# A change to a kernel

A Trainium2 kernel in raw Bass. Each change is traced through the code before it is run; then its result is given, and at the end why.

## The inputs

From the reference program:

~~~python
kernel_name = 'mk_dlrm_tower_d1_rec_r8_594f99'
~~~

The reference program's inputs, by name, type and shape:

~~~text
dense_ctx: float32 [1024, 16]
ids: int32 [1024, 39]
tbl_0: float32 [125000, 16]
tbl_1: float32 [125000, 16]
tbl_2: float32 [1000, 16]
tbl_3: float32 [1250, 16]
tbl_4: float32 [125000, 16]
tbl_5: float32 [1250, 16]
tbl_6: float32 [12500, 16]
tbl_7: float32 [1000, 16]
tbl_8: float32 [125000, 16]
tbl_9: float32 [12500, 16]
tbl_10: float32 [125000, 16]
tbl_11: float32 [1250, 16]
tbl_12: float32 [1250, 16]
tbl_13: float32 [125000, 16]
tbl_14: float32 [1000, 16]
tbl_15: float32 [12500, 16]
tbl_16: float32 [1000, 16]
tbl_17: float32 [12500, 16]
tbl_18: float32 [12500, 16]
tbl_19: float32 [1000, 16]
tbl_20: float32 [1000, 16]
tbl_21: float32 [125000, 16]
tbl_22: float32 [12500, 16]
tbl_23: float32 [125000, 16]
tbl_24: float32 [12500, 16]
tbl_25: float32 [125000, 16]
tbl_26: float32 [1000, 16]
tbl_27: float32 [125000, 16]
tbl_28: float32 [1250, 16]
tbl_29: float32 [12500, 16]
tbl_30: float32 [12500, 16]
tbl_31: float32 [1000, 16]
tbl_32: float32 [1000, 16]
tbl_33: float32 [12500, 16]
tbl_34: float32 [1250, 16]
tbl_35: float32 [125000, 16]
tbl_36: float32 [1250, 16]
tbl_37: float32 [12500, 16]
tbl_38: float32 [1250, 16]
W_top1: float32 [272, 512]
b_top1: float32 [512]
W_top2: float32 [512, 256]
b_top2: float32 [256]
W_top3: float32 [256, 1]
L0_rec_W0: float32 [128, 1521]
L0_rec_W1: float32 [128, 4992]
~~~

## The kernel

This version passes the check below.

~~~python
from contextlib import ExitStack
import concourse.bass as bass
import numpy as np
from concourse import mybir
F32 = mybir.dt.float32
F32R = mybir.dt.float32r
BF16 = mybir.dt.bfloat16
I32 = mybir.dt.int32
ALU = mybir.AluOpType
ACT = mybir.ActivationFunctionType
B, FIELDS, D, H = 1024, 39, 16, 128
HID1, HID2 = 512, 256
P = 128
BANK = 512
TILES = B // P
COLS = P * D
SHIFTS = 3
CH = SHIFTS * FIELDS
NCH = -(-(FIELDS // 2 + 1) // SHIFTS)
UNITS = 2 * NCH
HALF = COLS // 2
GRP = P // D
QUARTERS = COLS // BANK
GROUPS = BANK // P
FE = FIELDS + 1
A_AT, E_AT = 0, CH
DT = BANK * 2 // P
KT1, MT1 = 3, HID1 // P
MT2 = HID2 // P
NS, NB, NP, NX = 3, 4, 4, 2
HIGH_LEAD = 2
OWN_LAG = 3
TURN_AFTER, A_AFTER = 8, 20
AFTER_A_UNIT = {"g0": "x1t0", "h1a": "z2", "h2": "h1b", "y": "h2"}
def beside_units():
    work = [("x1t0", 0, 2 * BANK)]
    for q in range(QUARTERS):
        if q + 1 < QUARTERS:
            work += [("ecols", q + 1, P), (f"x1t{q + 1}", 0, 2 * BANK)]
        work += [(f"g{q * GROUPS + g}", 0, 4 * GRP * FE) for g in range(GROUPS)]
    for f in range(FIELDS):
        work.append(("z2", f, 4 * P))
        if f == TURN_AFTER:
            work += [(f"turn{n}", 0, DT * P) for n in range(2)]
        if f == A_AFTER:
            work += [(f"a{q}", 0, BANK) for q in range(QUARTERS)]
    work += [("ecols", 0, P)]
    work += [(h, m, 4 * KT1 * P) for h in ("h1a", "h1b") for m in range(MT1 // 2)]
    work += [("h2", m, 4 * MT1 * P) for m in range(MT2)] + [("y", 0, 4 * MT2 * P)]
    total, at, u, least, units = sum(w for *_, w in work), 0, 0, {}, [[] for _ in range(UNITS)]
    for piece, n, w in work:
        u = max(u, (at + w // 2) * (UNITS - 1) // total, least.get(AFTER_A_UNIT.get(piece), -1) + 1)
        units[u].append((piece, n))
        least[piece] = u
        at += w
    return units
BESIDE = beside_units()
FIRST_TURN, FIRST_A = 9, 10
LAST_PIECE = {"h1a": MT1 // 2 - 1, "h1b": MT1 // 2 - 1, "h2": MT2 - 1}
PREPARE = ("turn0", "turn1", "a0", "a1", "a2", "a3")
def unit_of(piece, n=0):
    return next(u for u in range(UNITS) if (piece, n) in BESIDE[u])
def scalar_uses(previous, following):
    pieces = dict.fromkeys(piece for unit in BESIDE for piece, _ in unit if piece not in ("ecols", "z2"))
    return [x for x in pieces if (following if x in PREPARE else previous)]
FULL, FINAL = scalar_uses(True, True), scalar_uses(True, False)
assert len(PREPARE) % NS == 0 and len(FULL) % NS == 0 and len(FINAL) % NS == 0
class Step:
    def __init__(self, i, t, kind="full"):
        self.i, self.t = i, t
        self.layer0 = kind != "tail"
        self.previous = kind != "first"
        self.following = kind in ("first", "full")
        self.order = scalar_uses(self.previous, self.following)
        self.before = (len(PREPARE) if kind == "first" else
                       2 * len(PREPARE) + (TILES - 2) * len(FULL) + len(FINAL) if kind == "tail" else
                       i * (2 * len(FULL)) + (2 * len(PREPARE) + (t - 1) * len(FULL)))
    def tile(self, scale, plus):
        return self.i * (2 * scale) + (self.t * scale + plus)
    def beside(self, u):
        if not self.previous:
            return ([("turn0", 0), ("turn1", 0)] * (u == FIRST_TURN) + [(f"a{q}", 0) for q in range(QUARTERS)] *
                    (u == FIRST_A) + [("ecols", 0)] * (u == unit_of("ecols")))
        return [(piece, n) for piece, n in BESIDE[u]
                if (self.following if piece in PREPARE else self.layer0 if (piece, n) == ("ecols", 0) else True)]
    def split_at(self):
        return (unit_of("turn0") if self.previous else FIRST_TURN) - 3
    def count_before(self, use):
        order = FULL if self.layer0 else FINAL
        return self.before + (order.index(use) + 1 - len(order))
    def count(self, use):
        return self.before + (self.order.index(use) + 1)
def slot(s, u, tiles_on=0):
    return ((s.t + tiles_on) * UNITS + u) % NP
class Opening(Step):
    def __init__(self):
        super().__init__(0, -1, "first")
        self.before = 0
def steps(eng, opening, step):
    opening(Opening())
    step(Step(0, 0, "first"))
    with eng.Fori(0, TILES // 2 - 1) as j:
        step(Step(j, 1))
        step(Step(j + 1, 0))
    step(Step(TILES // 2 - 1, 1, "final"))
    step(Step(TILES // 2, 0, "tail"))
def cin_tower(nc, ids, tables, dense_t, w0_ij, w0_ji, w1_t, w_top1, w_top2, w_top3, b_top1, b_top2,
              pick, ident_bf, ident_f, own_rows, out):
    with ExitStack() as ctx:
        def sb(name, shape, dt=F32):
            return ctx.enter_context(nc.sbuf_tensor(name, shape, dt))
        def psum(name, shape):
            return ctx.enter_context(nc.psum_tensor(name, shape, F32))
        def sem(name):
            return ctx.enter_context(nc.semaphore(name))
        pick_sb = sb("pick_sb", [CH, CH + FE], BF16)
        idb = sb("idb", [P, P], BF16)
        idf = sb("idf", [P, P])
        own = sb("own", [P, GRP])
        w0h = sb("w0h", [CH, NCH, H], F32R)
        w0l = sb("w0l", [CH, NCH, H], F32R)
        w1_sb = sb("w1_sb", [H, FIELDS, H])
        wt1 = sb("wt1", [P, KT1, HID1])
        wt2 = sb("wt2", [P, MT1, HID2])
        wt3 = sb("wt3", [P, MT2, P])
        bt1 = sb("bt1", [P, MT1])
        bt2 = sb("bt2", [P, MT2])
        dense_sb = sb("dense_sb", [P, B])
        idx = [sb(f"idx{t}", [P, FIELDS], I32) for t in range(2)]
        emb = [sb(f"emb{t}", [P, FIELDS, D]) for t in range(2)]
        rest = sb("rest", [P, FIELDS, D])
        parts = sb("parts", [P, D, 3, FIELDS], BF16)
        emb_t = [sb(f"emb_t{t}", [CH, P, D], BF16) for t in range(2)]
        opa = [sb(f"opa{t}", [CH, COLS]) for t in range(2)]
        opb = [sb(f"opb{n}", [CH, HALF]) for n in range(NB)]
        prod = [sb(f"prod{n}", [CH, HALF]) for n in range(NP)]
        prod_h = [sb(f"prod_h{n}", [CH, HALF], F32R) for n in range(NP)]
        prod_l = [sb(f"prod_l{n}", [CH, HALF], F32R) for n in range(NP)]
        x1 = sb("x1", [H, COLS])
        x1t = [sb(f"x1t{n}", [P, GROUPS, H]) for n in range(2)]
        ediag = [sb(f"ediag{n}", [P, GROUPS, GRP, FE]) for n in range(2)]
        g_sb = sb("g_sb", [H, FE, P])
        z2 = sb("z2", [H, P])
        h1 = sb("h1", [P, MT1, P])
        h2 = sb("h2", [P, MT2, P])
        y = sb("y", [1, B])
        w0_raw = [prod[n][:, 0:NCH * H].rearrange("p (c h) -> p c h", c=NCH) for n in range(2)]
        w0s = x1[0:CH, 0:NCH * H].rearrange("p (c h) -> p c h", c=NCH)
        x1_ps = psum("x1_ps", [P, COLS])
        s_ps = [psum(f"s_ps{n}", [P, BANK]) for n in range(NS)]
        misc_ps = psum("misc_ps", [P, BANK])
        loads = sem("loads")
        pads_ready = sem("pads_ready")
        w0_sum = sem("w0_sum")
        w0_high = sem("w0_high")
        w0_ready = sem("w0_ready")
        idx_ready = [sem(f"idx_ready{t}") for t in range(2)]
        tile_begun = sem("tile_begun")
        gathered = [sem(f"gathered{t}") for t in range(2)]
        part0_ready = sem("part0_ready")
        rest_ready = sem("rest_ready")
        part1_ready = sem("part1_ready")
        part2_ready = sem("part2_ready")
        s_full = sem("s_full")
        s_drained = sem("s_drained")
        a_ready = sem("a_ready")
        b_ready = [sem(f"b_ready{n}") for n in range(NB)]
        multiplied = sem("multiplied")
        high_ready = sem("high_ready")
        low_ready = sem("low_ready")
        unit_done = sem("unit_done")
        x1_ready = sem("x1_ready")
        ecol_full = sem("ecol_full")
        ediag_ready = sem("ediag_ready")
        z2_full = sem("z2_full")
        z2_ready = sem("z2_ready")
        y_stored = sem("y_stored")
        LOADS = [(pick_sb[:, :], pick.bitcast(BF16)), (idb[:, :], ident_bf.bitcast(BF16)),
                 (w0_raw[0], w0_ij), (w0_raw[1], w0_ji),
                 (idf[:, :], ident_f), (own[:, :], own_rows), (w1_sb[:, :, :], w1_t),
                 (wt2[:, :, :], w_top2.rearrange("(k p) n -> p k n", p=P)),
                 (wt3[:, :, :], w_top3.rearrange("(k p) n -> p k n", p=P)),
                 (bt1[:, :], b_top1), (bt2[:, :], b_top2),
                 (wt1[:, 0:2, :], w_top1[0:2 * P].rearrange("(k p) n -> p k n", p=P)),
                 (wt1[0:D, 2, :], w_top1[2 * P:2 * P + D]), (dense_sb[0:D, :], dense_t)]
        PADDED = 2
        block = ctx.enter_context(nc.Block())
        @block.sync
        def _(sp):
            def opening(_):
                for n, (dst, src) in enumerate(LOADS):
                    if n == len(LOADS) - PADDED:
                        sp.wait_ge(pads_ready, 2)
                    sp.dma_start(dst, src).then_inc(loads, 16)
            def step(s):
                if not s.layer0:
                    return
                for u in range(UNITS):
                    c, half = divmod(u, 2)
                    slot = (s.t * UNITS + u) % NB
                    cols = slice(half * HALF, (half + 1) * HALF)
                    if u == 0:
                        sp.wait_ge(a_ready, s.tile(1, 1))
                    sp.wait_ge(multiplied, s.tile(UNITS, u + 1))
                    for k in range(SHIFTS):
                        shift = SHIFTS * c + k
                        sp.dma_start(opb[slot][k * FIELDS:(k + 1) * FIELDS, :],
                                     opa[s.t][shift:shift + FIELDS, cols]).then_inc(b_ready[slot], 16)
            steps(sp, opening, step)
            tail = Step(TILES // 2, 0, "tail")
            sp.wait_ge(s_drained, tail.count("y") + NS)
            sp.dma_start(out, y[:, :]).then_inc(y_stored, 16)
            sp.wait_ge(y_stored, 16)
        @block.gpsimd
        def _(pool):
            nc.gpsimd.dma_start(idx[0][:, :], ids[0]).then_inc(idx_ready[0], 16)
            with pool.Fori(0, TILES // 2) as j:
                for t in range(2):
                    pool.wait_ge(idx_ready[t], j * 16 + 16)
                    pool.wait_ge(rest_ready, j * 2 + (t + 1))
                    pool.sem_inc(tile_begun, 1)
                    for f in range(FIELDS):
                        nc.gpsimd.indirect_dma_start(emb[t][:, f, :], None, tables[f],
                                                     bass.IndirectOffsetOnAxis(idx[t][:, f:f + 1], 0)
                                                     ).then_inc(gathered[t], 16)
                        if f == FIELDS // 2:
                            pool.wait_ge(rest_ready, j * 2 + (t + 2))
                            pool.sem_inc(tile_begun, 1)
                            nc.gpsimd.dma_start(idx[1 - t][:, :], ids[bass.ds(j * 2 + (t + 1), 1)].rearrange(
                                "a p f -> (a p) f")).then_inc(idx_ready[1 - t], 16)
            pool.wait_ge(idx_ready[0], (TILES // 2 + 1) * 16)
        @block.tensor
        def _(pe):
            def ring(s, use):
                pe.wait_ge(s_drained, s.count(use))
                return s_ps[s.order.index(use) % NS]
            def await_drained(s, use):
                pe.wait_ge(s_drained, s.count(use) + NS)
            def turn(s, half):
                bank = ring(s, f"turn{half}")[:, :].bitcast(BF16)
                if half == 0:
                    for part in (part0_ready, part1_ready, part2_ready):
                        pe.wait_ge(part, s.tile(1, 2))
                for d in range(DT):
                    mm = nc.tensor.transpose(bank[0:CH, d * P:(d + 1) * P],
                                             parts[:, half * DT + d, :, :].rearrange("p a f -> p (a f)"), idb[:, :])
                mm.then_inc(s_full, 1)
            def quarter(t, q):
                return emb_t[t][:, :, :].rearrange("p b d -> p (b d)")[:, q * BANK:(q + 1) * BANK]
            def operand_a(s, q):
                if q == 0:
                    await_drained(s, "turn1")
                nc.tensor.matmul(ring(s, f"a{q}")[0:CH, :], pick_sb[:, A_AT:A_AT + CH], quarter(1 - s.t if s.t >= 0 else 0, q),
                                 start=True, stop=True).then_inc(s_full, 1)
            def unit(s, u):
                c, half = divmod(u, 2)
                pe.wait_ge(low_ready, s.tile(UNITS, u + 1))
                if c == 0:
                    pe.wait_ge(x1_ready, s.tile(NX, half + 1))
                n = slot(s, u)
                passes = ((w0h, prod_h[n]), (w0h, prod_l[n]), (w0l, prod_h[n]))
                for k, (w, x) in enumerate(passes):
                    for q in range(2):
                        mm = nc.tensor.matmul(x1_ps[:, half * HALF + q * BANK:half * HALF + (q + 1) * BANK],
                                              w[:, c, :], x[:, q * BANK:(q + 1) * BANK],
                                              start=(c == 0 and k == 0),
                                              stop=(c == NCH - 1 and k == len(passes) - 1))
                mm.then_inc(unit_done, 1)
            def ecols(s, q):
                t = s.t if q == 0 else 1 - s.t
                pe.wait_ge(ediag_ready, s.tile(QUARTERS, (q or QUARTERS) - QUARTERS + 1))
                if q == 0 and s.previous:
                    pe.wait_ge(z2_ready, s.tile(1, 0))
                for g in range(GROUPS):
                    mm = nc.tensor.matmul(misc_ps[:, g * FE:(g + 1) * FE], quarter(t, q)[:, g * P:(g + 1) * P],
                                          pick_sb[:, E_AT:E_AT + FE], start=True, stop=True)
                mm.then_inc(ecol_full, 1)
            def x1_turn(s, q):
                pe.wait_ge(x1_ready, s.tile(NX, q // 2 + 1))
                bank = ring(s, f"x1t{q}")
                for g in range(GROUPS):
                    at = (q * GROUPS + g) * P
                    mm = nc.tensor.transpose(bank[:, g * P:(g + 1) * P], x1[:, at:at + P], idf[:, :])
                mm.then_inc(s_full, 1)
            def interact(s, n):
                q, g = divmod(n, GROUPS)
                if g == 0:
                    await_drained(s, f"x1t{q}")
                    pe.wait_ge(ediag_ready, s.tile(QUARTERS, q - QUARTERS + 2))
                nc.tensor.matmul(ring(s, f"g{n}")[:, 0:GRP * FE], x1t[q % 2][:, g, :],
                                 ediag[q % 2][:, g, :, :].rearrange("p b f -> p (b f)"),
                                 start=True, stop=True).then_inc(s_full, 1)
            def layer1(s, f):
                if f == 0:
                    await_drained(s, f"g{QUARTERS * GROUPS - 1}")
                    pe.wait_ge(ediag_ready, s.tile(QUARTERS, 1))
                mm = nc.tensor.matmul(misc_ps[:, 0:P], w1_sb[:, f, :], g_sb[:, f, :],
                                      start=(f == 0), stop=(f == FIELDS - 1))
                if f == FIELDS - 1:
                    mm.then_inc(z2_full, 1)
            def dense_layer(s, use, w, rows, m, outs, first=0):
                if m == 0:
                    ring(s, use)
                at = (first + m) * P
                for k, x in enumerate(rows):
                    mm = nc.tensor.matmul(s_ps[s.order.index(use) % NS][:, m * P:(m + 1) * P], w[:, k, at:at + P], x,
                                          start=(k == 0), stop=(k == len(rows) - 1))
                if m == outs - 1:
                    mm.then_inc(s_full, 1)
            def beside(s, u):
                for piece, n in s.beside(u):
                    if piece == "ecols":
                        ecols(s, n)
                    elif piece == "z2":
                        layer1(s, n)
                    elif piece in ("h1a", "h1b"):
                        if (piece, n) == ("h1a", 0):
                            pe.wait_ge(z2_ready, s.tile(1, 0))
                        dense_layer(s, piece, wt1, (g_sb[:, FIELDS, :], z2[:, :],
                                                    dense_sb[:, bass.ds(s.tile(P, -P), P)]), n, MT1 // 2,
                                    MT1 // 2 * (piece == "h1b"))
                    elif piece == "h2":
                        if n == 0:
                            await_drained(s, "h1b")
                        dense_layer(s, "h2", wt2, [h1[:, k, :] for k in range(MT1)], n, MT2)
                    elif piece == "y":
                        await_drained(s, "h2")
                        dense_layer(s, "y", wt3, [h2[:, k, :] for k in range(MT2)], n, 1)
                    elif piece.startswith("x1t"):
                        x1_turn(s, int(piece[3:]))
                    elif piece.startswith("turn"):
                        turn(s, int(piece[4:]))
                    elif piece.startswith("a"):
                        operand_a(s, int(piece[1:]))
                    elif piece.startswith("g"):
                        interact(s, int(piece[1:]))
            def opening(s):
                pe.sem_inc(unit_done, NP)
                pe.wait_ge(loads, 16 * len(LOADS))
                turn(s, 0)
                turn(s, 1)
                for q in range(QUARTERS):
                    operand_a(s, q)
                pe.wait_ge(w0_ready, 1)
            def step(s):
                for u in range(UNITS):
                    if s.layer0:
                        unit(s, u)
                    beside(s, u)
            steps(pe, opening, step)
        @block.scalar
        def _(act):
            def full(s, use):
                act.wait_ge(s_full, s.count(use))
                return s_ps[s.order.index(use) % NS]
            def split(s, n):
                t = 1 - s.t if s.t >= 0 else 0
                if n == 0:
                    whole = s.i + s.t if s.t >= 0 else 0
                    act.wait_ge(gathered[t], whole * (16 * FIELDS) + 16 * FIELDS)
                else:
                    act.wait_ge(rest_ready, s.tile(1, 2 + 2))
                nc.scalar.copy(parts[:, :, n, :], (emb[t] if n == 0 else rest)[:, :, :].rearrange("p f d -> p d f")
                               ).then_inc((part0_ready, part1_ready)[n], 1)
            def turned(s, half):
                t = 1 - s.t if s.t >= 0 else 0
                bank = full(s, f"turn{half}")
                nc.scalar.copy(emb_t[t][:, :, half * DT:(half + 1) * DT].rearrange("p b d -> p d b"),
                               bank[:, :].bitcast(BF16)[0:CH, :].rearrange("p (d b) -> p d b", d=DT)
                               ).then_inc(s_drained, 1)
            def operand_a(s, q):
                t = 1 - s.t if s.t >= 0 else 0
                nc.scalar.copy(opa[t][:, q * BANK:(q + 1) * BANK], full(s, f"a{q}")[0:CH, :]).then_inc(s_drained, 1)
                if q == QUARTERS - 1:
                    act.drain().then_inc(a_ready, 1)
            def high(s, u, tiles_on=0):
                act.wait_ge(multiplied, s.tile(UNITS, tiles_on * UNITS + u + 1 + NB))
                act.wait_ge(unit_done, s.tile(UNITS, tiles_on * UNITS + u + 1))
                n = slot(s, u, tiles_on)
                nc.scalar.copy(prod_h[n][:, :], prod[n][:, :]).then_inc(high_ready, 1)
            def x1_out(s, half):
                act.wait_ge(unit_done, s.tile(UNITS, UNITS - 1 + half + NP))
                cols = slice(half * HALF, (half + 1) * HALF)
                nc.scalar.copy(x1[:, cols], x1_ps[:, cols]).then_inc(x1_ready, 1)
            def g_out(s, n):
                nc.scalar.copy(g_sb[:, :, n * GRP:(n + 1) * GRP].rearrange("p f b -> p b f"),
                               full(s, f"g{n}")[:, 0:GRP * FE].rearrange("p (b f) -> p b f", b=GRP)
                               ).then_inc(s_drained, 1)
            def relu(s, use, dst, bias, outs, first=0):
                bank = full(s, use)
                for m in range(outs):
                    a = nc.scalar.activation(dst[:, first + m, :], bank[:, m * P:(m + 1) * P], ACT.Relu,
                                             bias=bias[:, first + m:first + m + 1])
                a.then_inc(s_drained, 1)
            def beside(s, u):
                for use, n in s.beside(u):
                    if use == "z2" and n == FIELDS - 1:
                        act.wait_ge(z2_full, s.tile(1, 0))
                        nc.scalar.copy(z2[:, :], misc_ps[:, 0:P]).then_inc(z2_ready, 1)
                    if use not in s.order or n != LAST_PIECE.get(use, 0):
                        continue
                    if use.startswith("x1t"):
                        q = int(use[3:])
                        nc.scalar.copy(x1t[q % 2][:, :, :].rearrange("p g h -> p (g h)"), full(s, use)[:, :]
                                       ).then_inc(s_drained, 1)
                    elif use.startswith("g"):
                        g_out(s, int(use[1:]))
                    elif use.startswith("turn"):
                        turned(s, int(use[4:]))
                    elif use.startswith("a"):
                        operand_a(s, int(use[1:]))
                    elif use == "h1a":
                        relu(s, use, h1, bt1, MT1 // 2)
                    elif use == "h1b":
                        relu(s, use, h1, bt1, MT1 // 2, MT1 // 2)
                    elif use == "h2":
                        relu(s, use, h2, bt2, MT2)
                    elif use == "y":
                        nc.scalar.copy(y[:, bass.ds(s.tile(P, -P), P)], full(s, use)[0:1, 0:P]).then_inc(s_drained, 1)
            def opening(s):
                act.sem_inc(s_drained, NS)
                act.sem_inc(x1_ready, NX)
                split(s, 0)
                split(s, 1)
                act.wait_ge(w0_sum, 1)
                nc.scalar.copy(w0h[:, :, :], w0s).then_inc(w0_high, 1)
                for half in range(2):
                    turned(s, half)
                for q in range(QUARTERS):
                    operand_a(s, q)
                for u in range(HIGH_LEAD):
                    high(s, u, 1)
            def step(s):
                for u in range(UNITS):
                    if s.layer0 and u + HIGH_LEAD < UNITS:
                        high(s, u + HIGH_LEAD)
                    elif s.layer0 and s.following:
                        high(s, u + HIGH_LEAD - UNITS, 1)
                    if s.following and u == s.split_at():
                        split(s, 0)
                    if s.following and u == s.split_at() + 1:
                        split(s, 1)
                    beside(s, u)
                    if s.layer0 and u >= UNITS - 2:
                        x1_out(s, u - (UNITS - 2))
            steps(act, opening, step)
        @block.vector
        def _(dve):
            def split(s, n):
                if n == 0:
                    t = 1 - s.t if s.t >= 0 else 0
                    dve.wait_ge(part0_ready, s.tile(1, 2))
                    nc.vector.tensor_tensor(rest[:, :, :], emb[t][:, :, :],
                                            parts[:, :, 0, :].rearrange("p d f -> p f d"),
                                            ALU.subtract).then_inc(rest_ready, 1)
                else:
                    dve.wait_ge(part1_ready, s.tile(1, 2))
                    nc.vector.tensor_tensor(parts[:, :, 2, :], rest[:, :, :].rearrange("p f d -> p d f"),
                                            parts[:, :, 1, :], ALU.subtract).then_inc(part2_ready, 1)
            def multiply(s, u):
                half, n = u % 2, s.t * UNITS + u
                if s.previous or u >= NP:
                    dve.wait_ge(low_ready, s.tile(UNITS, u + 1 - NP))
                dve.wait_ge(b_ready[n % NB], s.i * (2 * UNITS // NB * 16 * SHIFTS) + (n // NB + 1) * 16 * SHIFTS)
                nc.vector.tensor_tensor(prod[n % NP][:, :], opa[s.t][:, half * HALF:(half + 1) * HALF],
                                        opb[n % NB][:, :], ALU.mult).then_inc(multiplied, 1)
            def low(s, u, tiles_on=0):
                at = tiles_on * UNITS + u
                dve.wait_ge(unit_done, s.tile(UNITS, at + 1))
                dve.wait_ge(high_ready, s.tile(UNITS, at + 1))
                n = slot(s, u, tiles_on)
                nc.vector.tensor_tensor(prod_l[n][:, :], prod[n][:, :], prod_h[n][:, :].bitcast(F32),
                                        ALU.subtract).then_inc(low_ready, 1)
            def own_blocks(s, q):
                dve.wait_ge(s_drained, (s.count(f"x1t{q}") if q >= 2 else
                                        s.count_before(f"g{QUARTERS * GROUPS - 1}")) + NS)
                dve.wait_ge(ecol_full, s.tile(QUARTERS, q - QUARTERS + 1))
                shape = [P, GROUPS, GRP, FIELDS]
                cols = misc_ps[:, 0:GROUPS * FE].rearrange("p (g f) -> p g f", g=GROUPS)[:, :, 0:FIELDS]
                nc.vector.tensor_tensor(ediag[q % 2][:, :, :, 0:FIELDS], cols.unsqueeze(2).to_broadcast(shape),
                                        own[:, :].unsqueeze(1).unsqueeze(3).to_broadcast(shape),
                                        ALU.mult).then_inc(ediag_ready, 1)
            def opening(s):
                dve.sem_inc(multiplied, NB)
                dve.sem_inc(rest_ready, 2)
                dve.sem_inc(ediag_ready, 1)
                nc.vector.memset(wt1[:, KT1 - 1, :], 0.0).then_inc(pads_ready, 1)
                nc.vector.memset(dense_sb[:, :], 0.0).then_inc(pads_ready, 1)
                dve.wait_ge(loads, 16 * len(LOADS))
                nc.vector.tensor_tensor(w0s, w0_raw[0], w0_raw[1], ALU.add).then_inc(w0_sum, 1)
                for n in range(2):
                    nc.vector.tensor_copy(ediag[n][:, :, :, FIELDS],
                                          own[:, :].unsqueeze(1).to_broadcast([P, GROUPS, GRP]))
                split(s, 0)
                split(s, 1)
                dve.wait_ge(w0_high, 1)
                nc.vector.tensor_tensor(w0l[:, :, :], w0s, w0h[:, :, :].bitcast(F32),
                                        ALU.subtract).then_inc(w0_ready, 1)
            def step(s):
                for u in range(UNITS):
                    if s.layer0:
                        multiply(s, u)
                    if u:
                        if s.layer0:
                            low(s, u - 1)
                    elif s.previous:
                        low(s, UNITS - 1, -1)
                    for q in range(QUARTERS):
                        if s.previous and u == (unit_of("ecols", q) + OWN_LAG if q else 0):
                            own_blocks(s, q)
                    if s.following and u == s.split_at() + HIGH_LEAD:
                        split(s, 0)
                    if s.following and u == s.split_at() + HIGH_LEAD + 1:
                        split(s, 1)
            steps(dve, opening, step)
def _constants():
    one = 0x3F80
    part_field = np.arange(CH) % FIELDS
    wanted = [np.arange(CH) % FIELDS, np.arange(FE)]
    pick = np.where(part_field[:, None] == np.concatenate(wanted)[None, :], one, 0).astype(np.uint16)
    own_rows = (np.arange(P)[:, None] // D == np.arange(GRP)[None, :]).astype(np.float32)
    return {"pick": pick, "ident_bf": np.where(np.eye(P) == 1, one, 0).astype(np.uint16),
            "ident_f": np.eye(P, dtype=np.float32), "own_rows": own_rows}
def _pair_weights(w0):
    w = w0.reshape(H, FIELDS, FIELDS)
    ij = np.zeros((CH, NCH, H), w0.dtype)
    ji = np.zeros((CH, NCH, H), w0.dtype)
    i = np.arange(FIELDS)
    for t in range(NCH):
        for k in range(SHIFTS):
            s = SHIFTS * t + k
            rows = slice(k * FIELDS, (k + 1) * FIELDS)
            j = (i + s) % FIELDS
            ij[rows, t] = w[:, i, j].T
            if 0 < s < FIELDS // 2:
                ji[rows, t] = w[:, j, i].T
    return ij, ji
def kernel(**inputs):
    import concourse.bacc as bacc
    from concourse.bass_utils import run_bass_kernel_spmd
    a = {k: np.ascontiguousarray(v) for k, v in inputs.items()}
    arrays = {"ids": np.pad(a["ids"], ((0, P), (0, 0))).reshape(TILES + 1, P, FIELDS)}
    arrays |= {f"tbl_{f}": a[f"tbl_{f}"] for f in range(FIELDS)}
    arrays["dense_t"] = np.ascontiguousarray(a["dense_ctx"].T)
    arrays["w0_ij"], arrays["w0_ji"] = _pair_weights(a["L0_rec_W0"])
    arrays["w1_t"] = np.ascontiguousarray(a["L0_rec_W1"].reshape(H, H, FIELDS).transpose(1, 2, 0))
    arrays |= {"w_top1": a["W_top1"], "w_top2": a["W_top2"], "w_top3": np.pad(a["W_top3"], ((0, 0), (0, P - 1))),
               "b_top1": np.ascontiguousarray(a["b_top1"].reshape(MT1, P).T),
               "b_top2": np.ascontiguousarray(a["b_top2"].reshape(MT2, P).T)}
    arrays |= _constants()
    nc = bacc.Bacc("TRN2", target_bir_lowering=False, num_devices=1)
    ap = {k: nc.dram_tensor(k, v.shape, mybir.dt.from_np(v.dtype), kind="ExternalInput").ap()
          for k, v in arrays.items()}
    out = nc.dram_tensor("score", (1, B), F32, kind="ExternalOutput").ap()
    tables = [ap.pop(f"tbl_{f}") for f in range(FIELDS)]
    cin_tower(nc, tables=tables, out=out, **ap)
    r = run_bass_kernel_spmd(nc, [arrays], core_ids=[0])
    return r.results[0]["score"].reshape(B, 1)
~~~

## The check

Each version is built for the chip and then run in the instruction-level simulator with its race detector on. The run must end, and the outputs must be finite and agree with the reference within bounds. A version can fail by a data race, a semaphore race, a deadlock, NaN or inf, wrong values, a read of memory that it has not written, or a refusal by the build. The simulator fills memory that was never written with NaN and refuses most reads of bytes that still belong to an earlier tile.

## Change 1, to the kernel above

~~~diff
--- before.py
+++ after.py
@@ -31,71 +31,93 @@
 HIGH_LEAD = 2
 OWN_LAG = 3
 TURN_AFTER, A_AFTER = 8, 20
-AFTER_A_UNIT = {"g0": "x1t0", "h1a": "z2", "h2": "h1b", "y": "h2"}
+AFTER_A_UNIT = {"g8": "x1t2", "h1a": "z2", "h2": "h1b", "y": "h2"}
+PREPARE = ("turn0", "turn1", "a0", "a1", "a2", "a3")
+LAST_PIECE = {"h1a": MT1 // 2 - 1, "h1b": MT1 // 2 - 1, "h2": MT2 - 1}
 def beside_units():
-    work = [("x1t0", 0, 2 * BANK)]
-    for q in range(QUARTERS):
-        if q + 1 < QUARTERS:
-            work += [("ecols", q + 1, P), (f"x1t{q + 1}", 0, 2 * BANK)]
-        work += [(f"g{q * GROUPS + g}", 0, 4 * GRP * FE) for g in range(GROUPS)]
+    def turn(q):
+        return [(f"x1t{q}", 0, 2 * BANK)]
+    def interact(q):
+        return [(f"g{q * GROUPS + g}", 0, 4 * GRP * FE) for g in range(GROUPS)]
+    def ecols(q):
+        return [("ecols", q, P)]
+    def dense(piece, outs, depth):
+        return [(piece, m, 4 * depth * P) for m in range(outs)]
+    work = turn(2) + ecols(3) + turn(3) + interact(2) + interact(3)
     for f in range(FIELDS):
         work.append(("z2", f, 4 * P))
         if f == TURN_AFTER:
             work += [(f"turn{n}", 0, DT * P) for n in range(2)]
         if f == A_AFTER:
             work += [(f"a{q}", 0, BANK) for q in range(QUARTERS)]
-    work += [("ecols", 0, P)]
-    work += [(h, m, 4 * KT1 * P) for h in ("h1a", "h1b") for m in range(MT1 // 2)]
-    work += [("h2", m, 4 * MT1 * P) for m in range(MT2)] + [("y", 0, 4 * MT2 * P)]
+    work += ecols(0) + dense("h1a", MT1 // 2, KT1) + dense("h1b", MT1 // 2, KT1) + turn(0)
+    work += dense("h2", MT2, MT1) + ecols(1) + turn(1) + dense("y", 1, MT2)
+    work += interact(0) + ecols(2) + interact(1)
     total, at, u, least, units = sum(w for *_, w in work), 0, 0, {}, [[] for _ in range(UNITS)]
     for piece, n, w in work:
-        u = max(u, (at + w // 2) * (UNITS - 1) // total, least.get(AFTER_A_UNIT.get(piece), -1) + 1)
+        u = max(u, (at + w // 2) * UNITS // total, least.get(AFTER_A_UNIT.get(piece), -1) + 1)
         units[u].append((piece, n))
         least[piece] = u
         at += w
     return units
-BESIDE = beside_units()
-FIRST_TURN, FIRST_A = 9, 10
-LAST_PIECE = {"h1a": MT1 // 2 - 1, "h1b": MT1 // 2 - 1, "h2": MT2 - 1}
-PREPARE = ("turn0", "turn1", "a0", "a1", "a2", "a3")
+def first_units():
+    units = [[] for _ in range(UNITS)]
+    for u, pieces in FIRST.items():
+        units[u] = pieces
+    return units
+FIRST = {8: [("ecols", 0), ("x1t0", 0)], 9: [("ecols", 1), ("x1t1", 0)],
+         10: [(f"g{n}", 0) for n in range(GROUPS)],
+         11: [(piece, 0) for piece in PREPARE] + [("ecols", 2)],
+         13: [(f"g{n}", 0) for n in range(GROUPS, 2 * GROUPS)]}
+BESIDE, BESIDE_FIRST = beside_units(), first_units()
+OF_THIS_TILE = (("x1t0", 0), ("x1t1", 0), ("ecols", 0), ("ecols", 1), ("ecols", 2)) + tuple(
+    (f"g{n}", 0) for n in range(2 * GROUPS))
 def unit_of(piece, n=0):
     return next(u for u in range(UNITS) if (piece, n) in BESIDE[u])
-def scalar_uses(previous, following):
-    pieces = dict.fromkeys(piece for unit in BESIDE for piece, _ in unit if piece not in ("ecols", "z2"))
-    return [x for x in pieces if (following if x in PREPARE else previous)]
-FULL, FINAL = scalar_uses(True, True), scalar_uses(True, False)
-assert len(PREPARE) % NS == 0 and len(FULL) % NS == 0 and len(FINAL) % NS == 0
 class Step:
     def __init__(self, i, t, kind="full"):
         self.i, self.t = i, t
         self.layer0 = kind != "tail"
         self.previous = kind != "first"
         self.following = kind in ("first", "full")
-        self.order = scalar_uses(self.previous, self.following)
-        self.before = (len(PREPARE) if kind == "first" else
-                       2 * len(PREPARE) + (TILES - 2) * len(FULL) + len(FINAL) if kind == "tail" else
-                       i * (2 * len(FULL)) + (2 * len(PREPARE) + (t - 1) * len(FULL)))
+        self.order = self.scalar_uses()
+        self.before = OPENING_USES if kind == "first" else (
+            OPENING_USES + FIRST_USES + (t - 1) * FULL_USES + i * (2 * FULL_USES) if kind != "tail" else
+            OPENING_USES + FIRST_USES + (TILES - 2) * FULL_USES + FINAL_USES)
+        self.first_slot = OPENING_USES if kind == "first" else OPENING_USES + FIRST_USES
+    def scalar_uses(self):
+        return list(dict.fromkeys(piece for u in range(UNITS) for piece, _ in self.beside(u)
+                                  if piece not in ("ecols", "z2")))
     def tile(self, scale, plus):
         return self.i * (2 * scale) + (self.t * scale + plus)
     def beside(self, u):
-        if not self.previous:
-            return ([("turn0", 0), ("turn1", 0)] * (u == FIRST_TURN) + [(f"a{q}", 0) for q in range(QUARTERS)] *
-                    (u == FIRST_A) + [("ecols", 0)] * (u == unit_of("ecols")))
-        return [(piece, n) for piece, n in BESIDE[u]
-                if (self.following if piece in PREPARE else self.layer0 if (piece, n) == ("ecols", 0) else True)]
+        return [(piece, n) for piece, n in (BESIDE if self.previous else BESIDE_FIRST)[u]
+                if (self.following if piece in PREPARE else
+                    self.layer0 if (piece, n) in OF_THIS_TILE else self.previous)]
+    def own_blocks_at(self, q):
+        return unit_of("ecols", q) + OWN_LAG + (UNITS if q == 3 else 0)
     def split_at(self):
-        return (unit_of("turn0") if self.previous else FIRST_TURN) - 3
+        return next(u for u in range(UNITS) if ("turn0", 0) in self.beside(u)) - 3
     def count_before(self, use):
-        order = FULL if self.layer0 else FINAL
-        return self.before + (order.index(use) + 1 - len(order))
+        return self.before + (FULL.index(use) + 1 - FULL_USES)
     def count(self, use):
         return self.before + (self.order.index(use) + 1)
+    def ring_slot(self, use):
+        return (self.first_slot + self.order.index(use)) % NS
 def slot(s, u, tiles_on=0):
     return ((s.t + tiles_on) * UNITS + u) % NP
 class Opening(Step):
     def __init__(self):
         super().__init__(0, -1, "first")
-        self.before = 0
+        self.order, self.before, self.first_slot = PREPARE, 0, 0
+OPENING_USES = len(PREPARE)
+FIRST_USES = FULL_USES = FINAL_USES = 0
+FULL = Step(0, 1).order
+FIRST_USES, FULL_USES, FINAL_USES = (len(Step(0, 0, "first").order), len(FULL), len(Step(0, 1, "final").order))
+assert FULL_USES % NS == 0 and FINAL_USES % NS == 0
+for use in ("g3", "g7"):
+    for step in (Step(0, 0, "first"), Step(0, 1, "final")):
+        assert step.order[::-1].index(use) >= FULL[::-1].index(use)
 def steps(eng, opening, step):
     opening(Opening())
     step(Step(0, 0, "first"))
@@ -196,7 +218,7 @@
                 if not s.layer0:
                     return
                 for u in range(UNITS):
-                    c, half = divmod(u, 2)
+                    half, c = divmod(u, NCH)
                     slot = (s.t * UNITS + u) % NB
                     cols = slice(half * HALF, (half + 1) * HALF)
                     if u == 0:
@@ -233,7 +255,7 @@
         def _(pe):
             def ring(s, use):
                 pe.wait_ge(s_drained, s.count(use))
-                return s_ps[s.order.index(use) % NS]
+                return s_ps[s.ring_slot(use)]
             def await_drained(s, use):
                 pe.wait_ge(s_drained, s.count(use) + NS)
             def turn(s, half):
@@ -253,7 +275,7 @@
                 nc.tensor.matmul(ring(s, f"a{q}")[0:CH, :], pick_sb[:, A_AT:A_AT + CH], quarter(1 - s.t if s.t >= 0 else 0, q),
                                  start=True, stop=True).then_inc(s_full, 1)
             def unit(s, u):
-                c, half = divmod(u, 2)
+                half, c = divmod(u, NCH)
                 pe.wait_ge(low_ready, s.tile(UNITS, u + 1))
                 if c == 0:
                     pe.wait_ge(x1_ready, s.tile(NX, half + 1))
@@ -267,16 +289,17 @@
                                               stop=(c == NCH - 1 and k == len(passes) - 1))
                 mm.then_inc(unit_done, 1)
             def ecols(s, q):
-                t = s.t if q == 0 else 1 - s.t
-                pe.wait_ge(ediag_ready, s.tile(QUARTERS, (q or QUARTERS) - QUARTERS + 1))
+                back = q == 3
+                pe.wait_ge(ediag_ready, s.tile(QUARTERS, q + 1 - QUARTERS * back))
                 if q == 0 and s.previous:
                     pe.wait_ge(z2_ready, s.tile(1, 0))
+                t = 1 - s.t if back else s.t
                 for g in range(GROUPS):
                     mm = nc.tensor.matmul(misc_ps[:, g * FE:(g + 1) * FE], quarter(t, q)[:, g * P:(g + 1) * P],
                                           pick_sb[:, E_AT:E_AT + FE], start=True, stop=True)
                 mm.then_inc(ecol_full, 1)
             def x1_turn(s, q):
-                pe.wait_ge(x1_ready, s.tile(NX, q // 2 + 1))
+                pe.wait_ge(x1_ready, s.tile(NX, NX + 1 if q < 2 else 2))
                 bank = ring(s, f"x1t{q}")
                 for g in range(GROUPS):
                     at = (q * GROUPS + g) * P
@@ -286,7 +309,7 @@
                 q, g = divmod(n, GROUPS)
                 if g == 0:
                     await_drained(s, f"x1t{q}")
-                    pe.wait_ge(ediag_ready, s.tile(QUARTERS, q - QUARTERS + 2))
+                    pe.wait_ge(ediag_ready, s.tile(QUARTERS, q + 2 - (QUARTERS if q >= 2 else 0)))
                 nc.tensor.matmul(ring(s, f"g{n}")[:, 0:GRP * FE], x1t[q % 2][:, g, :],
                                  ediag[q % 2][:, g, :, :].rearrange("p b f -> p (b f)"),
                                  start=True, stop=True).then_inc(s_full, 1)
@@ -303,7 +326,7 @@
                     ring(s, use)
                 at = (first + m) * P
                 for k, x in enumerate(rows):
-                    mm = nc.tensor.matmul(s_ps[s.order.index(use) % NS][:, m * P:(m + 1) * P], w[:, k, at:at + P], x,
+                    mm = nc.tensor.matmul(s_ps[s.ring_slot(use)][:, m * P:(m + 1) * P], w[:, k, at:at + P], x,
                                           start=(k == 0), stop=(k == len(rows) - 1))
                 if m == outs - 1:
                     mm.then_inc(s_full, 1)
@@ -352,7 +375,7 @@
         def _(act):
             def full(s, use):
                 act.wait_ge(s_full, s.count(use))
-                return s_ps[s.order.index(use) % NS]
+                return s_ps[s.ring_slot(use)]
             def split(s, n):
                 t = 1 - s.t if s.t >= 0 else 0
                 if n == 0:
@@ -379,7 +402,7 @@
                 n = slot(s, u, tiles_on)
                 nc.scalar.copy(prod_h[n][:, :], prod[n][:, :]).then_inc(high_ready, 1)
             def x1_out(s, half):
-                act.wait_ge(unit_done, s.tile(UNITS, UNITS - 1 + half + NP))
+                act.wait_ge(unit_done, s.tile(UNITS, (half + 1) * NCH + NP))
                 cols = slice(half * HALF, (half + 1) * HALF)
                 nc.scalar.copy(x1[:, cols], x1_ps[:, cols]).then_inc(x1_ready, 1)
             def g_out(s, n):
@@ -441,8 +464,8 @@
                     if s.following and u == s.split_at() + 1:
                         split(s, 1)
                     beside(s, u)
-                    if s.layer0 and u >= UNITS - 2:
-                        x1_out(s, u - (UNITS - 2))
+                    if s.layer0 and u % NCH == NCH - 1:
+                        x1_out(s, u // NCH)
             steps(act, opening, step)
         @block.vector
         def _(dve):
@@ -458,7 +481,7 @@
                     nc.vector.tensor_tensor(parts[:, :, 2, :], rest[:, :, :].rearrange("p f d -> p d f"),
                                             parts[:, :, 1, :], ALU.subtract).then_inc(part2_ready, 1)
             def multiply(s, u):
-                half, n = u % 2, s.t * UNITS + u
+                half, n = u // NCH, s.t * UNITS + u
                 if s.previous or u >= NP:
                     dve.wait_ge(low_ready, s.tile(UNITS, u + 1 - NP))
                 dve.wait_ge(b_ready[n % NB], s.i * (2 * UNITS // NB * 16 * SHIFTS) + (n // NB + 1) * 16 * SHIFTS)
@@ -471,10 +494,13 @@
                 n = slot(s, u, tiles_on)
                 nc.vector.tensor_tensor(prod_l[n][:, :], prod[n][:, :], prod_h[n][:, :].bitcast(F32),
                                         ALU.subtract).then_inc(low_ready, 1)
-            def own_blocks(s, q):
-                dve.wait_ge(s_drained, (s.count(f"x1t{q}") if q >= 2 else
-                                        s.count_before(f"g{QUARTERS * GROUPS - 1}")) + NS)
-                dve.wait_ge(ecol_full, s.tile(QUARTERS, q - QUARTERS + 1))
+            def own_blocks(s, q, back):
+                use = ("g11", "g15", "g3", "g7")[q]
+                if back:
+                    dve.wait_ge(s_drained, s.count_before(use) + NS)
+                elif use in s.order:
+                    dve.wait_ge(s_drained, s.count(use) + NS)
+                dve.wait_ge(ecol_full, s.tile(QUARTERS, q + 1 - QUARTERS * back))
                 shape = [P, GROUPS, GRP, FIELDS]
                 cols = misc_ps[:, 0:GROUPS * FE].rearrange("p (g f) -> p g f", g=GROUPS)[:, :, 0:FIELDS]
                 nc.vector.tensor_tensor(ediag[q % 2][:, :, :, 0:FIELDS], cols.unsqueeze(2).to_broadcast(shape),
@@ -506,8 +532,9 @@
                     elif s.previous:
                         low(s, UNITS - 1, -1)
                     for q in range(QUARTERS):
-                        if s.previous and u == (unit_of("ecols", q) + OWN_LAG if q else 0):
-                            own_blocks(s, q)
+                        back, at = divmod(s.own_blocks_at(q), UNITS)
+                        if u == at and (s.previous if back else s.layer0):
+                            own_blocks(s, q, back)
                     if s.following and u == s.split_at() + HIGH_LEAD:
                         split(s, 0)
                     if s.following and u == s.split_at() + HIGH_LEAD + 1:
~~~

### Trace

1. The hunks in the diff's order.
- Schedule tables: `beside_units` reordered, `first_units` added, `OF_THIS_TILE`; `Step` gets a new `order`, `before`, `first_slot`, `ring_slot`, `own_blocks_at`.
- SP, PE, DVE: unit index becomes `half, c = divmod(u, NCH)`, touching `opb`, `opa`, `x1_ps`.
- PE/ACT ring: `s_ps[s.ring_slot(use)]`.
- PE `ecols`, `x1_turn`, `interact`: new values on `ediag_ready`, `x1_ready`; `misc_ps`, `ediag`, `x1t`.
- ACT: `x1_out` after units 6 and 13.
- DVE: `own_blocks` with `back`, new guards and places.

2. The schedule. Total work is 60416, 14 units. Placement gives: 0: x1t2, ecols3, x1t3; 1: g8-g12; 2: g13-g15, z2 f=0; 3: z2 1-8; 4: turn0, turn1, z2 9-13; 5: z2 14-20, a0; 6: a1-a3, z2 21-26; 7: z2 27-34; 8: z2 35-38, ecols0; 9: h1a, h1b; 10: x1t0, h2; 11: ecols1, x1t1, y, g0; 12: g1-g3, ecols2, g4; 13: g5-g7. `FULL` has 30 uses, final 24, first 16, tail 14. 30 and 24 divide by 3. The g3/g7 asserts hold: reversed indices are 4 and 0 in `FULL`, 10 and 0 in first, 4 and 0 in final.

3. Do ring slots stay continuous, since 16 is not a multiple of 3? Opening uses 0-5 start at slot 0, first starts at 6, later steps at 22, and 22, 52, 202 and tail 226 are all 1 mod 3. `ring_slot` matches. SP's last wait is 226+14+3 = 243; increments are 3+6+16+180+24+14 = 243, with y last. `before` is now an int plus a loop expression; the earlier code put the expression on the left. Nothing printed shows the reflected addition refused; a small doubt remains.

4. x1. `x1_out` half 0 waits `unit_done` for 7+4 in the tile, which is units 0-6, exactly half 0. In tile T its `x1_ready` value is 2T+3, which `x1_turn` q<2 awaits. q>=2 in step T awaits 2T+2, half 1 of tile T-1. `unit` at c=0 awaits 2T+1 or 2T+2, the drain of the same half one tile back. Is x1 overwritten too early? Half 0 is rewritten only after unit 6 of the next tile, behind x1t0/x1t1 on PE; the Trainium skill's tensor engine page says matmuls start and complete in program order. Half 1 is rewritten after unit 13, behind x1t2/x1t3 of unit 0. `w0s` aliases x1: its readers precede `w0_ready`, awaited before any unit. Closed.

5. `x1_ps`: half 0 is banks 0-1, half 1 banks 2-3, so ACT draining one half does not meet PE writing the other. `start` at c=0 opens each bank's group, which then runs through seven units of one half. SP, DVE and PE all use the same (half, c), so weights and shifts agree.

6. `misc_ps`. Own block (T,q) raises `ediag_ready` to 4T+q+2. `ecols` q in 0..2 awaits 4T+q+1; q=3 in the next step awaits 4T'+0, where T'=T+1, which is own q2. z2 starts after 4T'+1, own q3. ecols0 follows z2 38 and waits `z2_ready`. Each writer follows the previous reader.

7. Own block places: q0 at 8+3=11; q1 at 11+3=14, so back=1, unit 0 of the next step; q2 at 15, unit 1; q3 at 17, unit 3. Does q1 landing in the next step deadlock? PE in unit 12 stops at ecols2 for 4T+3. DVE must pass `multiply(T+1,0)`: `b_ready` needs `a_ready`, whose a3 was in unit 6; SP needs the unit-10 multiply. `low(13)` needs `unit_done` 14(T+1), meaning unit 9 done, and high(13), which ACT issues at iteration 11 before its beside work. All are available, so own q1 runs. g4 then needs x1t1 drained (ACT 11) and g1 drained (ACT 12); high(T+1,0) needs unit 10 done. Closed.

8. First step. PE unit 9's ecols1 waits 2, from DVE iteration 11. That needs high(10) (ACT 8), units 0-6, and DVE split(0) at iteration 10, fed by ACT split(0) at iteration 8. ACT at 9 wants multiply(11) and unit 7, then `rest_ready` 4; DVE gives multiply(11), own q0, then waits part1. No circle. Unit 11 issues turns and a's before ecols2; ecols2 waits 3, which DVE gives at step 1 unit 0 once a3 is copied and opb loaded. Unit 9 is done, so low(13) passes. g7 needs g4 drained at ACT 13, where high needs unit 11 and the multiply of step 1 unit 1. That passes.

9. Step T units 0-3. PE unit 1 includes g12, awaiting own q3 at DVE unit 3. low(2) needs high(2) from ACT iteration 0 and unit 12 of the previous tile; own q3 needs ecols3 (PE unit 0) and g7 drained in the previous step. ACT iteration 1 waits multiply(3), then does split(0), which DVE awaits after own q3. DVE unit 4 gives multiply(4), then awaits part1 from ACT iteration 2. Closed.

10. `ediag` reuse. Prior readers of buffers for q0..q3 are g11, g15, g3, g7. Is `count_before` right for g15, now used with back although the assert covers only g3 and g7? In the tail: 226+10-30 = 206, while g15 in final is 202+10 = 212. The guard waits for 209 where 215 would be the drain of g15, so it is short by six. However, the same call waits `ecol_full` at 4*8+2-4 = 30, raised by ecols1 of tile 7 in unit 11 on PE, behind g15 in unit 2. PE completes in order, so g15's read has ended. For g3 in the tail: 226-4 = 222 = 202+20, exact. After first: g3 waits count 18 against a true 12, and 18 is a3, drained in unit 11.

11. Other reuse. `g_sb` columns of g0 are rewritten at unit 11, after h1a/h1b on PE in unit 9. `x1t[0]`: g8-g11 end in unit 1, x1t0 drains in unit 10; g0-g3 end in unit 12, x1t2 drains next step. `x1t[1]`: likewise g12-g15 by unit 2 and g4-g7 by unit 13. `emb_t[1-t]` is rewritten by turn0 in unit 4, after ecols3 in unit 0. `opa[1-t]` is rewritten from unit 5; ACT's high(7) has waited a multiply of this tile, behind all of the previous tile's multiplies and their DMA waits. `parts` at unit 1 follow the drained turns.

12. Tail: previous is true and layer0 false, so x1t2, ecols3, x1t3, g8-g15, z2, h1, h2, y remain; own q1, q2, q3 run, q0 does not. ecols3 reads `emb_t[1]`, tile 7's buffer. Complete.

13. Weighing: the riskiest access is own q1 writing `ediag[1]` in the tail behind the short `count_before("g15")`; `dve.wait_ge(ecol_full, s.tile(QUARTERS, q + 1 - QUARTERS * back))` closes it. No cycle or overlap was found, so a pass is forecast.

Verdict before the run: it passes the check (chance of passing: 88 in 100).

### Result

The version passed the check.

## Why change 1 passed

A near version deadlocked:

~~~text
DeadlockException: Deadlock detected!
simulate(): machine quiescent with 20 timeline(s) still parked — deadlock:
  Core 0: ACT waits for DVE, DVE waits for SP, SP waits for ACT.
  The program has branches, so an instruction said to be still to come may never run.
  Core 0: ACT is stuck at I-2133 (EventSemaphore, just before kernel.py:404): multiplied (Sem121) is 18 and must be >= 19. DVE I-2867 (TensorTensor, kernel.py:489) would add 1, but DVE is stuck at it; 41 more instructions would add to it.
  Core 0: DVE is stuck at I-2867 (TensorTensor, kernel.py:
~~~

From that version to this one:

~~~diff
--- before.py
+++ after.py
@@ -56,5 +56,5 @@
     total, at, u, least, units = sum(w for *_, w in work), 0, 0, {}, [[] for _ in range(UNITS)]
     for piece, n, w in work:
-        u = max(u, (at + w // 2) * (UNITS - 1) // total, least.get(AFTER_A_UNIT.get(piece), -1) + 1)
+        u = max(u, (at + w // 2) * UNITS // total, least.get(AFTER_A_UNIT.get(piece), -1) + 1)
         units[u].append((piece, n))
         least[piece] = u
@@ -68,6 +68,5 @@
 FIRST = {8: [("ecols", 0), ("x1t0", 0)], 9: [("ecols", 1), ("x1t1", 0)],
          10: [(f"g{n}", 0) for n in range(GROUPS)],
-         11: [("turn0", 0), ("turn1", 0), ("ecols", 2)],
-         12: [(a, 0) for a in PREPARE[2:]],
+         11: [(piece, 0) for piece in PREPARE] + [("ecols", 2)],
          13: [(f"g{n}", 0) for n in range(GROUPS, 2 * GROUPS)]}
 BESIDE, BESIDE_FIRST = beside_units(), first_units()
~~~

The place that could most easily have broken is the first step. At ACT iteration 12, `high(s, u + HIGH_LEAD - UNITS, 1)` handles tile 1 unit 0 before `beside(s, u)`. It waits for `multiplied` 14+0+1+4 = 19. That multiply needs `b_ready`. SP fills `opb` for tile 1 only after `a_ready`, and ACT raises `a_ready` after copying a3.

The passing table has `11: [(piece, 0) for piece in PREPARE] + [("ecols", 2)]`. ACT therefore copies a0 to a3 in iteration 11, ahead of that wait. `ecols` 2 also stands last in the unit. It waits for `ediag_ready` 3, which own block q1 raises at DVE step 1 unit 0, behind the same multiply, so PE issues the operand matmuls before it.

The near version had `12: [(a, 0) for a in PREPARE[2:]]`, which put the copies behind the wait. Its message fits: `multiplied` "is 18 and must be >= 19", where 18 is `NB` = 4 plus the 14 multiplies of tile 0, and "ACT waits for DVE, DVE waits for SP, SP waits for ACT". The rule comes from the code: each engine's block runs in program order, so a wait cannot be met by work behind it. The near version differs in the `UNITS` scaling too. That edit moves own block q1 from unit 13 to the next step, but the cycle does not need it.

On a chip. No chip run of this version is shown, and a pass in the simulator leaves that open.

The trace in hindsight. The forecast was right. Step 8 decided it: it placed "turns and a's before ecols2" and made own block q1 follow a3. Step 8 is incomplete, though. It never names the ACT iteration 12 wait for `multiplied` 19, which stands before that iteration's copies and is what the near version hit. Step 7 treats the matching wait only for later steps, where a3 is in unit 6. Step 13 ranks the short guard for g15 as the riskiest access (209 against 215), and its closure through `ecol_full` 30 holds. The result settles the doubt of step 3 that an int plus a loop expression might be refused.

To carry over. When pieces of a software pipeline move between units, check for each engine that no wait on the next tile's work stands before the copy that this work needs, and do so separately for the hand-written first step.
